# A change to a kernel

A Trainium2 kernel in raw Bass. Each change is traced through the code before it is run; then its result is given, and at the end why.

## The inputs

The reference program's inputs, by name, type and shape:

~~~text
x: float32 [4, 512, 512]
ctx_512: float32 [4, 512, 128]
mask_SxS2_bk1: bool [512, 512]
mask_BxS2_bf0: bool [4, 512]
L0_attn_W_qkv: float32 [512, 1536]
L0_attn_W_o: float32 [512, 512]
L0_xattn_Wq: float32 [128, 128]
L0_xattn_bq: float32 [128]
L0_xattn_Wk: float32 [128, 128]
L0_xattn_bk: float32 [128]
L0_ffn_rms_weight: float32 [512]
L0_ffn_router_w: float32 [512, 8]
L0_ffn_w_gate: float32 [8, 512, 256]
L0_ffn_w_up: float32 [8, 512, 256]
L0_ffn_w_down: float32 [8, 256, 512]
L0_ffn_sw_gate: float32 [512, 256]
L0_ffn_sw_up: float32 [512, 256]
L0_ffn_sw_down: float32 [256, 512]
~~~

## The kernel

This version passes the check below. Parts that the changes do not touch are left out, as marked.

~~~python
from contextlib import ExitStack
import numpy as np
import concourse.bass as bass
from concourse import mybir
F32 = mybir.dt.float32
F32R = mybir.dt.float32r
BF16 = mybir.dt.bfloat16
U8 = mybir.dt.uint8
ALU = mybir.AluOpType
ACT = mybir.ActivationFunctionType
AX_X = mybir.AxisListType.X
P = 128
B, S, D = 4, 512, 512
HEADS, HD = 16, 32
CTX = 128
NT = S // P
KT = D // P
GROUPS = 4
HPG = HEADS // GROUPS
E, FF = 8, 256
FT = FF // P
TILES = B * NT
TOP = 2
SLOT_TILES = (TOP * TILES * P + E * (P - 1)) // P
LN_EPS, RMS_EPS = 1e-5, 1e-6
ATT_SCALE = HD ** -0.5
X_SCALE = CTX ** -0.5
MASK = -1.5e38
LEAST = -1.0e37
MASKED = -1e30
ROW_ALIBI, ROW_MAX, ROW_END = 3 * HD, 3 * HD + 4, 3 * HD + 6
SM_PIECES = [(0, 0, 4), (1, 0, 2), (1, 2, 2)] + [(q, j, 1) for q in (2, 3) for j in range(HPG)]
N_SM = len(SM_PIECES) + 1
SM_GROUPS = ((0, 1, 2), (3, 4, 5), (6, 7, 8), (9, 10))
PROJ_PARTS = (range(0, KT // 2), range(KT // 2, KT))
ST_PIECES = ((0,), (1, 3), (2,))
N_ST = len(ST_PIECES) * HPG
P_AT = {0: 0, 1: 512, 3: 896, 2: 1024}
N_V, N_WO, N_CTX, N_PROJ, N_XT = NT, NT, 4, 2, NT
ZERO_PARTS = GROUPS
WK_START = N_XT + N_PROJ
WK_BEFORE = N_WO + N_CTX + GROUPS
WK_PER = N_V + GROUPS * N_PROJ + N_XT + WK_BEFORE
HI_PER = GROUPS * N_PROJ + N_XT
STACK_SP, STACK_POOL = 4 * HPG, 2 * HPG
def alibi_rows():
    slope = (2.0 ** (-8.0 / np.arange(1, HEADS + 1, dtype=np.float32))).astype(np.float32)
    hi = (slope.view(np.uint32) & np.uint32(0xFFFFF000)).view(np.float32)
    lo = slope - hi
    pos = np.arange(S, dtype=np.float32) - S // 2
    q = np.zeros((ROW_MAX - ROW_ALIBI, HEADS, S), np.float32)
    k = np.zeros((ROW_END - ROW_ALIBI, HEADS, S), np.float32)
    q[0], q[1], q[2], q[3] = hi[:, None], lo[:, None], pos, pos
    k[0], k[1], k[2], k[3] = pos, pos, -hi[:, None], -lo[:, None]
    k[4:] = 1.0
    return q, k
def raw(ap):
    return ap.bitcast(F32)
class Tick:
    def __init__(self, base=0):
        self.base, self.n = base, 0
    def up(self, k=1):
        self.n += k
        return self.base + self.n
    def now(self):
        return self.base + self.n
def nth(s, g):
    return s.b * (GROUPS // 2) + g // 2 + 1
class Step:
    def __init__(self, b, first=False, last=False, tail=False):
        self.b, self.first, self.last, self.tail = b, first, last, tail
        self.main = not tail
        self.before = not first
        self.wk_base = WK_START + b * WK_PER - (0 if first else WK_BEFORE) - (WK_START if tail else 0)
    def projects(self, g):
        return self.main and not (self.last and g == GROUPS - 1)
    def turns(self, g):
        return self.main and not self.last and g == GROUPS - 1
def over_batches(eng, body):
    body(Step(0, first=True))
    with eng.Fori(1, B - 1) as b:
        body(Step(b))
    body(Step(B - 1, last=True))
    body(Step(B, tail=True))
def attention_part(nc, io, x2_dram, mv_dram, slots_dram):
    with ExitStack() as st:
        sb = lambda name, shape, dt=F32: st.enter_context(nc.sbuf_tensor(name, shape, dt))
        banks = lambda name: [st.enter_context(nc.psum_tensor(f"{name}{i}", [P, 512], F32)) for i in range(2)]
        sem = lambda name: st.enter_context(nc.semaphore(name))
        pair = lambda name, shape: [sb(f"{name}_{p}", shape, F32R) for p in ("hi", "lo")]
        Wqk, Wv, Wo = pair("Wqk", [P, KT, 2 * D]), pair("Wv", [P, KT, D]), pair("Wo", [P, KT, D])
        XT = pair("XT", [P, KT, S])
        QS, KS = sb("QS", [P, 2, HPG, S], F32R), sb("KS", [P, 2, HPG, S], F32R)
        qT, kT = pair("qT", [P, S]), pair("kT", [P, S])
        V = sb("V", [P, NT, HEADS // 2, 3 * HD])
        PT = sb("PT", [P, 2, 1280])
        Yf, Sf = sb("Yf", [P, S]), sb("Sf", [P, S])
        Y = pair("Y", [P, GROUPS, S])
        NM = sb("NM", [P, HPG * NT])
        MT = pair("MT", [HPG * NT, P])
        XN = sb("XN", [P, 2, D])
        XL, XR = sb("XL", [P, NT, D]), sb("XR", [P, NT, D])
        Z, SC, AK = sb("Z", [P, D]), sb("SC", [P, D]), sb("AK", [P, D], BF16)
        CX = Z[:].rearrange("p (t c) -> p t c", t=NT)
        ctxT, qpT, kpT = sb("ctxT", [P, S]), sb("qpT", [P, S]), sb("kpT", [P, S])
        XW, XWT, bqk = sb("XW", [P, 2, P]), sb("XWT", [P, 2, P]), sb("bqk", [P, 2])
        AM, KM = sb("AM", [P, NT, S], BF16), sb("KM", [P, B, S], BF16)
        ident, identb = sb("ident", [P, P]), sb("identb", [P, P], BF16)
# ... lines 109 to 116 left out
        W_STAGE = [PT[:, :, :].rearrange("p a n -> p (a n)"), V[:, :, :, :].rearrange("p t m n -> p (t m n)")]
        AM_U8 = Yf[:].bitcast(U8).rearrange("p (t s) -> p t s", t=NT)
        KM_U8 = Sf[:].bitcast(U8).rearrange("p (t s) -> p t s", t=B)
        SM, ST, O, WK = banks("SM"), banks("ST"), banks("O"), banks("WK")
# ... lines 121 to 132 left out
        ones_ready = sem("ones_ready")
# ... lines 134 to 139 left out
        wk_ready, wk_free = sem("wk_ready"), sem("wk_free")
# ... lines 141 to 150 left out
            def tiles(dram, b):
                return dram[bass.ds(b, 1)].rearrange("o (t p) d -> p (o t) d", p=P)
# ... lines 153 to 168 left out
            def stack(wk_done, slot):
                sp.wait_ge(wk_free, wk_done)
                for j in range(HPG):
                    r = slice(HD * j, HD * j + HD)
                    sp.dma_start(raw(QS[0:HD, slot, j, :]), raw(qT[0][r, :])).then_inc(stack_in[slot], 16)
                    sp.dma_start(raw(QS[HD:2 * HD, slot, j, :]), raw(qT[0][r, :])).then_inc(stack_in[slot], 16)
                    sp.dma_start(raw(KS[0:HD, slot, j, :]), raw(kT[0][r, :])).then_inc(stack_in[slot], 16)
                    sp.dma_start(raw(KS[2 * HD:3 * HD, slot, j, :]), raw(kT[0][r, :])).then_inc(stack_in[slot], 16)
# ... lines 177 to 235 left out
            def rsqrt1(b):
                pool.wait_ge(stat1, b + 1)
                nc.gpsimd.tensor_tensor(rs1[:], rs1[:], mhalf[:], ALU.pow).then_inc(rs1_ready, 1)
            rsqrt1(0)
            def pause():
                if paused.n or not isinstance(paused.base, int) or paused.base:
                    pool.wait_ge(pool_s, paused.now())
                nc.gpsimd.tensor_tensor(idle[:, 0:1], mhalf[:, 0:1], mhalf[:, 0:1], ALU.mult).then_inc(pool_s, 1)
                paused.up()
            paused = Tick(0)
            def alibi(slot, heads):
                pool.dma_start(QS[ROW_ALIBI:ROW_MAX, slot, :, :], io["alq"][:, heads, :]).then_inc(alibi_in[slot], 16)
                pool.dma_start(KS[ROW_ALIBI:ROW_END, slot, :, :], io["alk"][:, heads, :]).then_inc(alibi_in[slot], 16)
            def stack(wk_done, slot):
                pool.wait_ge(wk_free, wk_done)
                pause()
                for j in range(HPG):
                    r = slice(HD * j, HD * j + HD)
                    pool.dma_start(raw(QS[2 * HD:3 * HD, slot, j, :]), raw(qT[1][r, :])).then_inc(stack_in2[slot], 16)
                    pool.dma_start(raw(KS[HD:2 * HD, slot, j, :]), raw(kT[1][r, :])).then_inc(stack_in2[slot], 16)
# ... lines 256 to 297 left out
        def _(pe):
            def three(out, pairs, start=True, stop=True):
                terms = [t for (ah, al), (bh, bl) in pairs for t in ((ah, bh), (ah, bl), (al, bh))]
                for i, (a, b) in enumerate(terms):
                    ins = nc.tensor.matmul(out, a, b, start=start and i == 0, stop=stop and i == len(terms) - 1,
                                           skip_group_check=True)
                return ins
            def item(wk, free=True):
                n = wk.up()
                if free:
                    pe.wait_ge(wk_free, n - 2)
                return WK[(wk.n - 1) % 2]
            def turn_x(wk, b, tiles, start=False):
                for t in tiles:
                    bank = item(wk, free=not (start and t < 2))
                    pe.wait_ge(xn_ready, b * NT + t + 1)
                    for k in range(KT):
                        ins = nc.tensor.transpose(bank[:, k * P:(k + 1) * P], XN[:, t % 2, k * P:(k + 1) * P], ident[:])
                    ins.then_inc(wk_ready, 1)
            def project(wk, g, i, ks=range(KT)):
                if g == 0 and i == 0:
                    pe.wait_ge(wk_free, wk.now())
                bank = item(wk) if ks[0] == 0 else WK[(wk.n - 1) % 2]
                c = slice(i * D + g * P, i * D + g * P + P)
                ins = three(bank[:], [((Wqk[0][:, k, c], Wqk[1][:, k, c]), (XT[0][:, k, :], XT[1][:, k, :])) for k in ks],
                            start=ks[0] == 0, stop=ks[-1] == KT - 1)
                if ks[-1] == KT - 1:
                    ins.then_inc(wk_ready, 1)
            def row_maxima(s, g, u, pieces):
                if pieces[0] == 0:
                    pe.wait_ge(stack_in[g % 2], nth(s, g) * STACK_SP * 16)
                    pe.wait_ge(stack_in2[g % 2], nth(s, g) * STACK_POOL * 16)
                    pe.wait_ge(alibi_in[g % 2], nth(s, g) * 2 * 16)
                for i in pieces:
                    q, j0, nj = SM_PIECES[i]
                    if not (s.first and g == 0 and i < 2):
                        pe.wait_ge(sm_free, u * N_SM + i - 1)
                    bank, w = SM[i % 2], (q + 1) * P
                    for n in range(nj):
                        nc.tensor.matmul(bank[:, n * w:(n + 1) * w], QS[0:ROW_MAX, g % 2, j0 + n, q * P:(q + 1) * P],
                                         KS[0:ROW_MAX, g % 2, j0 + n, 0:w], start=(n == 0), stop=False,
                                         skip_group_check=True)
                        ins = nc.tensor.matmul(bank[:, (n + 1) * w - P:(n + 1) * w], identb[:], causal[:],
                                               start=False, stop=True, skip_group_check=True)
                    ins.then_inc(sm_ready, 1)
            def turn_maxima(u):
                pe.wait_ge(sm_free, (u + 1) * N_SM - 1)
                nc.tensor.transpose(SM[(N_SM - 1) % 2][0:HPG * NT, 0:P], NM[:], ident[:]).then_inc(sm_ready, 1)
            def scores(s, g, u, j):
                for n, piece in enumerate(ST_PIECES):
# ... lines 348 to 360 left out
            def values(s, g, u, j):
# ... lines 362 to 365 left out
                if g == 0 and j == 0:
                    pe.wait_ge(wk_free, s.wk_base + N_V)
                    pe.wait_ge(ones_ready, 1)
                h = g * HPG + j
                a = HD * (h % 2)
# ... lines 371 to 381 left out
                project(wk, 0, i)
            def body(s):
                wk = Tick(s.wk_base)
                for g in range(GROUPS):
                    u = s.b * GROUPS + g
                    for n in range(len(SM_GROUPS) if s.main else 0):
                        row_maxima(s, g, u, SM_GROUPS[n])
                        if g == 0:
                            bank, c = item(wk), slice(n * P, (n + 1) * P)
                            three(bank[:], [((XT[0][:, k, c], XT[1][:, k, c]), (Wv[0][:, k, :], Wv[1][:, k, :]))
                                            for k in range(KT)]).then_inc(wk_ready, 1)
                        elif s.turns(g):
                            turn_x(wk, s.b + 1, (n,))
                        elif s.projects(g) and n < 3:
                            project(wk, g + 1, n // 2, PROJ_PARTS[n % 2])
                    if s.main:
                        turn_maxima(u)
                    if s.projects(g):
                        if g == 0 or s.turns(g):
                            project(wk, (g + 1) % GROUPS, 0)
# ... lines 402 to 409 left out
                    if g == 0 and s.before:
# ... lines 411 to 413 left out
                        for i in range(2):
                            ins = nc.tensor.transpose(bank[:, i * P:(i + 1) * P], XW[:, i, :], ident[:])
                        ins.then_inc(wk_ready, 1)
                        bank = item(wk)
                        pe.wait_ge(ctx_in, s.b * 16)
                        for t in range(NT):
                            ins = nc.tensor.transpose(bank[:, t * P:(t + 1) * P], CX[:, t, :], ident[:])
                        ins.then_inc(wk_ready, 1)
                        ctx_ready = wk.now()
                        pe.wait_ge(y_done, s.b * GROUPS)
# ... lines 424 to 454 left out
            def hi_x(wk):
                for t in range(NT):
                    act.wait_ge(wk_ready, wk.up())
                    nc.scalar.activation(XT[0][:, :, t * P:(t + 1) * P], WK[(wk.n - 1) % 2][:].rearrange(
                        "p (k n) -> p k n", k=KT), ACT.Copy).then_inc(hi_ready, 1)
            def hi_qk(wk, s=None, g=0):
                for i, (dst, scale) in enumerate(((qT[0], ATT_SCALE), (kT[0], 1.0))):
                    act.wait_ge(wk_ready, wk.up())
                    if i == 0 and s:
                        act.wait_ge(stack_in[g % 2], nth(s, g) * STACK_SP * 16)
                        act.wait_ge(stack_in2[g % 2], nth(s, g) * STACK_POOL * 16)
                    nc.scalar.activation(dst[:], WK[(wk.n - 1) % 2][:], ACT.Copy, scale=scale).then_inc(hi_ready, 1)
# ... lines 467 to 469 left out
            def exps(s, g, u, j):
                i = u * HPG + j
                for n, piece in enumerate(ST_PIECES):
                    m = j * len(ST_PIECES) + n
                    if n == 0 and not (s.first and g == 0 and j < 2):
                        act.wait_ge(o_ready, i - 1)
                    act.wait_ge(st_ready, u * N_ST + m + 1)
                    w = sum(S - kb * P for kb in piece)
                    at = P_AT[piece[0]]
                    nc.scalar.activation(PT[:, j % 2, at:at + w], ST[m % 2][:, 0:w], ACT.Exp).then_inc(p_ready, 1)
            def outputs(s, g, u, j):
                i, bank = u * HPG + j, O[j % 2]
                act.wait_ge(o_ready, i + 1)
                if j == 0 and not (s.first and g == 0):
                    act.wait_ge(y_done, u)
                r, odd = slice(j * HD, (j + 1) * HD), j % 2
                lower, upper = bank[0:HD, :], bank[HD:2 * HD, :]
                if s.first and g == 0 and j == 0:
                    act.wait_ge(mask_ready, B)
                nc.scalar.activation(Yf[r, :], upper if odd else lower, ACT.Copy)
                nc.scalar.activation(Sf[r, :], lower if odd else upper, ACT.Copy).then_inc(o_free, 1)
# ... lines 491 to 516 left out
        def _(dve):
            d = Tick(0)
            def pause():
                nc.vector.memset(idle[:, 1:2], 0.0)
            def statistics(b):
                dve.wait_ge(xl_in, (b + 1) * 16)
                for t in range(NT):
                    nc.vector.bn_stats(stats[:, t, :], XL[:, t, :]).then_inc(dv, 1)
                dve.wait_ge(dv, d.up(NT))
                pause()
                for t in range(NT):
                    nc.vector.bn_aggr(mv1[:, t, :], stats[:, t, :]).then_inc(dv, 1)
                dve.wait_ge(dv, d.up(NT))
                nc.vector.tensor_scalar(rs1[:], mv1[:, :, 1], LN_EPS, None, ALU.add).then_inc(stat1, 1)
            def normalise(b, t):
                nc.vector.tensor_scalar(XN[:, t % 2, :], XL[:, t, :], mv1[:, t, 0:1], rs1[:, t:t + 1],
                                        ALU.subtract, ALU.mult).then_inc(xn_ready, 1)
            def first_tiles(b):
                dve.wait_ge(rs1_ready, b + 1)
                normalise(b, 0)
                normalise(b, 1)
            def lo_x(wk, hi, b, tiles):
                for t in tiles:
                    dve.wait_ge(wk_ready, wk.up())
                    dve.wait_ge(hi_ready, hi.up())
                    c = slice(t * P, (t + 1) * P)
                    nc.vector.tensor_tensor(XT[1][:, :, c], WK[(wk.n - 1) % 2][:].rearrange("p (k n) -> p k n", k=KT),
                                            XT[0][:, :, c].bitcast(F32), ALU.subtract).then_inc(wk_free, 1)
                    if t + 2 < NT:
                        normalise(b, t + 2)
            def lo_qk(wk, hi):
                for i, (pr, scale) in enumerate(((qT, ATT_SCALE), (kT, 1.0))):
                    dve.wait_ge(wk_ready, wk.up())
                    dve.wait_ge(hi_ready, hi.up())
                    nc.vector.scalar_tensor_tensor(out=pr[1][:], in0=WK[(wk.n - 1) % 2][:], scalar=scale,
                                                   in1=pr[0][:].bitcast(F32), op0=ALU.mult,
                                                   op1=ALU.subtract).then_inc(wk_free, 1)
            statistics(0)
            for k in range(KT):
# ... lines 556 to 564 left out
            lo_qk(wk, hi)
            dve.wait_ge(am_in, 16)
            nc.vector.tensor_scalar(AM[:], AM_U8, MASK, None, ALU.mult).then_inc(sc_ready, 1)
            dve.wait_ge(km_in, 16 * B)
            for b in range(B):
                nc.vector.tensor_scalar(KM[:, b, :], KM_U8[:, b, :], MASK, None, ALU.mult).then_inc(mask_ready, 1)
            def maxima(s, g, u, pieces):
                for i in pieces:
                    q, j0, nj = SM_PIECES[i]
                    dve.wait_ge(sm_ready, u * N_SM + i + 1)
                    w = (q + 1) * P
                    c = slice(j0 * NT + q, (j0 + nj - 1) * NT + q + 1, NT)
                    nc.vector.tensor_reduce(NM[:, c], SM[i % 2][:, 0:nj * w].rearrange("p (j n) -> p j n", j=nj), AX_X,
                                            ALU.max, negate=True).then_inc(sm_free, 1)
            def split_maxima(s, g, u):
                dve.wait_ge(sm_ready, (u + 1) * N_SM)
                if g:
                    dve.wait_ge(mrow_in[(g - 1) % 2], nth(s, g - 1) * 2 * 16)
                elif not s.first:
                    dve.wait_ge(mrow_in[(g - 1) % 2], s.b * (GROUPS // 2) * 2 * 16)
                bank = SM[(N_SM - 1) % 2]
                nc.vector.tensor_copy(MT[0][:], bank[0:HPG * NT, 0:P]).then_inc(dv, 1)
                dve.wait_ge(dv, d.up())
                nc.vector.tensor_tensor(MT[1][:], bank[0:HPG * NT, 0:P], MT[0][:].bitcast(F32),
                                        ALU.subtract).then_inc(sm_free, 1)
            def finish_unit(u, g):
                dve.wait_ge(o_free, (u + 1) * HPG)
                nc.vector.reciprocal(Sf[:], Sf[:]).then_inc(dv, 1)
                dve.wait_ge(dv, d.up())
                nc.vector.tensor_tensor(Yf[:], Yf[:], Sf[:], ALU.mult).then_inc(dv, 1)
                dve.wait_ge(dv, d.up())
                nc.vector.tensor_copy(Y[0][:, g, :], Yf[:]).then_inc(dv, 1)
                dve.wait_ge(dv, d.up())
                nc.vector.tensor_tensor(Y[1][:, g, :], Yf[:], Y[0][:, g, :].bitcast(F32), ALU.subtract).then_inc(y_done, 1)
            def residual(wk, b):
                for t in range(NT):
                    dve.wait_ge(wk_ready, wk.up())
                    if t == 0:
                        dve.wait_ge(xr_in, (b + 1) * 16)
# ... lines 604 to 613 left out
            def turn_context(wk):
                dve.wait_ge(wk_ready, wk.up())
                nc.vector.tensor_copy(XWT[:], WK[(wk.n - 1) % 2][:, 0:2 * P].rearrange("p (a n) -> p a n", a=2)).then_inc(wk_free, 1)
                dve.wait_ge(wk_ready, wk.up())
                nc.vector.tensor_copy(ctxT[:], WK[(wk.n - 1) % 2][:]).then_inc(wk_free, 1)
            def context(wk):
                for i, dst in enumerate((qpT, kpT)):
                    dve.wait_ge(wk_ready, wk.up())
                    nc.vector.tensor_scalar(dst[:], WK[(wk.n - 1) % 2][:], bqk[:, i:i + 1], None, ALU.add).then_inc(wk_free, 1)
# ... lines 623 to 651 left out
            def body(s):
# ... lines 653 to 660 left out
                hi = Tick(HI_PER * s.b + WK_START)
                for g in range(GROUPS):
                    u = s.b * GROUPS + g
                    if s.turns(g):
                        first_tiles(s.b + 1)
                    for n in range(len(SM_GROUPS) if s.main else 0):
                        maxima(s, g, u, SM_GROUPS[n])
                        if g == 0:
                            dve.wait_ge(wk_ready, wk.up())
                            if s.first and n == 0:
                                dve.wait_ge(ones_ready, 1)
                            nc.vector.tensor_copy(V[:, n, :, :].rearrange("p m (c d) -> p m c d", c=3)[:, :, 0:3:2, :],
                                                  WK[(wk.n - 1) % 2][:].rearrange("p (m c d) -> p m c d", c=2, d=HD)
                                                  ).then_inc(wk_free, 1)
                        elif s.turns(g):
                            lo_x(wk, hi, s.b + 1, (n,))
                    if s.main:
                        split_maxima(s, g, u)
                    if s.projects(g):
                        lo_qk(wk, hi)
# ... lines 681 to 695 left out
            DV_PER = GROUPS * 3 + 2 * NT + 2 * NT + GROUPS + 3 * GROUPS
            start = d.base + d.n
            over_batches(dve, body)
def routing_constants():
    expert = np.arange(E, dtype=np.float32)
    full = np.arange(TILES, dtype=np.float32) * P
    before = (expert[None, :] < expert[:, None]).astype(np.float32)
    tile = np.arange(SLOT_TILES, dtype=np.float32)
    row = np.concatenate([expert, full, before.ravel(), tile])
    return np.ascontiguousarray(np.broadcast_to(row, (P, row.size)))
def router_and_shared(nc, io, x2_dram, mv_dram, slots_dram, HR, G, SL, EID, load_experts):
    with ExitStack() as st:
        sb = lambda name, shape, dt=F32: st.enter_context(nc.sbuf_tensor(name, shape, dt))
        bank = lambda name: st.enter_context(nc.psum_tensor(name, [P, 512], F32))
        sem = lambda name: st.enter_context(nc.semaphore(name))
        pair = lambda name, shape: [sb(f"{name}_{p}", shape, F32R) for p in ("hi", "lo")]
        WS, WSD, RW = pair("WS", [P, KT, 2 * FF]), pair("WSD", [P, FT, D]), pair("RW", [P, KT, E])
        HT = pair("HT", [P, KT, S])
        AT = pair("AT", [P, FT, S])
        XB = sb("XB", [P, NT, D])
        SG = sb("SG", [P, FT, S])
        rms = sb("rms_b", [P, D])
        RWf = sb("RWf", [P, KT, E])
        L = sb("L", [P, TILES, E])
        M8, I8, I8f = sb("M8", [P, TILES, E]), sb("I8", [P, TILES, E], mybir.dt.uint32), sb("I8f", [P, TILES, E])
        OH = [sb(f"OH{k}", [P, TILES, E]) for k in range(TOP)]
        OHb = sb("OHb", [P, TILES, E], BF16)
        RK, TMP = sb("RK", [P, TILES, E]), sb("TMP", [P, TILES, E])
# ... lines 724 to 731 left out
        ident, lower, ones = sb("ident2", [P, P]), sb("lower", [P, P], BF16), sb("ones2", [P, P], BF16)
# ... lines 733 to 735 left out
        WK = [bank(f"WKb{i}") for i in range(2)]
        GU = [bank(f"GUb{i}") for i in range(2 * FT)]
        LG = bank("LG")
        RB = bank("RB")
# ... lines 740 to 746 left out
        wk_ready, wk_free, hi_ready = sem("f_wk"), sem("f_wkf"), sem("f_hi")
# ... lines 748 to 750 left out
        scat = [sem(f"f_scat{b}") for b in range(B)]
        gu_ready, sg_ready, at0_ready, at_hi, at_ready = [sem(f"f_{n}") for n in ("gu", "sg", "at0", "at_hi", "at")]
        dv = sem("f_dv")
        block = st.enter_context(nc.Block())
        SPIECES = KT + FT
        ORDER = (B - 1,) + tuple(range(B - 1))
        def turned_at(n):
            return TILES + (n - 1) * 2 * NT
        def down_at(n):
            return TILES + n * 2 * NT + (NT if n < B - 1 else 0)
        @block.sync
        def _(sp):
            x2 = x2_dram.rearrange("b (t p) d -> b p t d", p=P)
            sp.dma_start(mv[:].rearrange("p (b t) c -> p b (t c)", b=B), mv_dram.rearrange("b p n -> p b n")).then_inc(mv_in, 16)
            sp.dma_start(HR[:, 0:NT, :], x2[0]).then_inc(x_in[0], 16)
            sp.dma_start(rms[:], io["rms"].rearrange("(a d) -> a d", a=1).broadcast_to([P, D])).then_inc(rms_in, 16)
            sp.dma_start(RWf[:], io["router"].rearrange("(k p) e -> p k e", p=P)).then_inc(rw_in, 16)
            for b in range(1, B):
                sp.dma_start(HR[:, b * NT:(b + 1) * NT, :], x2[b]).then_inc(x_in[b], 16)
            sp.dma_start(cst[:], io["cst"]).then_inc(c_in, 16)
            for k in range(SPIECES):
# ... lines 772 to 781 left out
            for n, b in enumerate(ORDER):
                for t in range(NT):
                    if n:
                        sp.wait_ge(wk_free, down_at(n - 1) + t + 1)
                    sp.dma_start(XB[:, t, :], x2[b][:, t, :]).then_inc(xb_in[t], 16)
                if n == 0:
                    load_experts(sp)
        @block.gpsimd
        def _(pool):
# ... lines 791 to 813 left out
            for b in ORDER:
                for t in range(b * NT, (b + 1) * NT):
                    for k in range(TOP):
                        pool.indirect_dma_start(out=slots_dram, out_offset=bass.IndirectOffsetOnAxis(ap=SL[k][:, t:t + 1], axis=0),
                                                in_=HR[:, t, :], in_offset=None).then_inc(scat[b], 16)
            for b in range(B):
                pool.wait_ge(scat[b], NT * TOP * 16)
        @block.tensor
        def _(pe):
            def three(out, pairs):
                terms = [t for (ah, al), (bh, bl) in pairs for t in ((ah, bh), (ah, bl), (al, bh))]
                for i, (a, b) in enumerate(terms):
                    ins = nc.tensor.matmul(out, a, b, start=(i == 0), stop=(i == len(terms) - 1))
                return ins
            pe.wait_ge(pc, 8)
            pe.wait_ge(w_lo, 1)
            def turn(i, at):
                pe.wait_ge(wk_free, at - 1)
                for k in range(KT):
                    ins = nc.tensor.transpose(WK[at % 2][:, k * P:(k + 1) * P], HR[:, i, k * P:(k + 1) * P], ident[:])
                ins.then_inc(wk_ready, 1)
            for i in range(TILES + 1):
                if i < TILES:
                    pe.wait_ge(h_ready, i + 1)
                    if i >= 2:
                        turn(i, i)
                    else:
                        for k in range(KT):
                            ins = nc.tensor.transpose(WK[i][:, k * P:(k + 1) * P], HR[:, i, k * P:(k + 1) * P], ident[:])
                        ins.then_inc(wk_ready, 1)
                if i:
                    pe.wait_ge(wk_free, i)
                    c = slice((i - 1) % NT * P, ((i - 1) % NT + 1) * P)
                    three(LG[:, (i - 1) * E:i * E], [((HT[0][:, k, c], HT[1][:, k, c]), (RW[0][:, k, :], RW[1][:, k, :]))
                                                     for k in range(KT)]).then_inc(lg_ready, 1)
            def ranks():
                pe.wait_ge(oh_ready, 1)
                nc.tensor.matmul(RB[:, 0:TILES * E], lower[:], OHb[:].rearrange("p t e -> p (t e)"), start=True, stop=False,
                                 skip_group_check=True)
                for t in range(TILES - 1):
                    n = TILES - 1 - t
                    nc.tensor.matmul(RB[:, (t + 1) * E:TILES * E].rearrange("p (t e) -> p t e", e=E), ones[:],
                                     OHb[:, t:t + 1, :].broadcast_to([P, n, E]), start=False, stop=(n == 1),
                                     skip_group_check=True)
                for t in range(TILES):
                    ins = nc.tensor.matmul(RB[:, TILES * E:(TILES + 1) * E], ones[:], OHb[:, t, :], start=(t == 0),
                                           stop=(t == TILES - 1), skip_group_check=True)
                ins.then_inc(rk_ready, 1)
            pe.wait_ge(w_lo, SPIECES + 1)
            for n, b in enumerate(ORDER):
                if n:
                    pe.wait_ge(wk_free, turned_at(n) + NT)
                for f in range(FT):
                    for i, c0 in enumerate((0, FF)):
                        if n:
                            pe.wait_ge(at0_ready, (n - 1) * FT + f + 1)
                        c = slice(c0 + f * P, c0 + (f + 1) * P)
                        three(GU[2 * f + i][:], [((WS[0][:, k, c], WS[1][:, k, c]), (HT[0][:, k, :], HT[1][:, k, :]))
                                                 for k in range(KT)]).then_inc(gu_ready, 1)
                if n == 0:
                    ranks()
                if n < B - 1:
                    for t in range(NT):
                        turn(ORDER[n + 1] * NT + t, turned_at(n + 1) + t)
                at = down_at(n)
                for t in range(NT):
                    pe.wait_ge(wk_free, at + t - 1)
                    if t == 0:
                        pe.wait_ge(at_ready, FT * (n + 1))
                    c = slice(t * P, (t + 1) * P)
                    three(WK[t % 2][:], [((AT[0][:, f, c], AT[1][:, f, c]), (WSD[0][:, f, :], WSD[1][:, f, :]))
                                         for f in range(FT)]).then_inc(wk_ready, 1)
        @block.scalar
        def _(act):
            act.wait_ge(rw_in, 16)
            nc.scalar.activation(RW[0][:], RWf[:], ACT.Copy).then_inc(w_hi, 1)
            def hi_w(k):
                act.wait_ge(w_in[k % 2], 32 * (k // 2 + 1) if k < KT else 32 * (KT // 2) + 16)
                dst = WS[0][:, k, :] if k < KT else WSD[0][:, k - KT, :]
                nc.scalar.activation(dst, SG[:, k % 2, :], ACT.Copy).then_inc(w_hi, 1)
            def hi_h(t, at):
                act.wait_ge(wk_ready, at + 1)
                nc.scalar.activation(HT[0][:, :, t * P:(t + 1) * P], WK[at % 2][:].rearrange("p (k n) -> p k n", k=KT),
                                     ACT.Copy).then_inc(hi_ready, 1)
            def scaled(i):
                act.wait_ge(h0_ready, i + 1)
                nc.scalar.activation(HR[:, i, :], HR[:, i, :], ACT.Copy, scale=rs[:, i:i + 1]).then_inc(h_ready, 1)
            act.wait_ge(rs_ready, 1)
            scaled(0)
            scaled(1)
            for i in range(TILES):
                if i >= NT:
                    act.wait_ge(lg_ready, i - NT + 1)
                hi_h(i % NT, i)
                if i + 2 < TILES:
                    scaled(i + 2)
                if i % 2 and i // 2 < SPIECES:
                    hi_w(i // 2)
            act.wait_ge(e2_in, 1)
            nc.scalar.activation(G[1][:], G[1][:], ACT.Exp).then_inc(e2_out, 1)
            for n in range(B):
                for f in range(FT):
                    act.wait_ge(gu_ready, (n * FT + f) * 2 + 1)
                    if n:
                        act.wait_ge(at_ready, (n - 1) * FT + f + 1)
                    nc.scalar.activation(SG[:, f, :], GU[2 * f][:], ACT.Silu).then_inc(sg_ready, 1)
                if n < B - 1:
                    act.wait_ge(gu_ready, (n + 1) * 2 * FT)
                    for t in range(NT):
                        hi_h(t, turned_at(n + 1) + t)
                for f in range(FT):
                    act.wait_ge(at0_ready, n * FT + f + 1)
                    if n and f == 0:
                        act.wait_ge(wk_ready, down_at(n - 1) + NT)
                    nc.scalar.activation(AT[0][:, f, :], SG[:, f, :], ACT.Copy).then_inc(at_hi, 1)
        @block.vector
        def _(dve):
            d = Tick(0)
            def lo_h(t, at, hi):
                dve.wait_ge(wk_ready, at + 1)
                dve.wait_ge(hi_ready, hi + 1)
                c = slice(t * P, (t + 1) * P)
                nc.vector.tensor_tensor(HT[1][:, :, c], WK[at % 2][:].rearrange("p (k n) -> p k n", k=KT),
                                        HT[0][:, :, c].bitcast(F32), ALU.subtract).then_inc(wk_free, 1)
            def lo_w(k):
                dve.wait_ge(w_hi, k + 2)
                pr, n = (WS, k) if k < KT else (WSD, k - KT)
                nc.vector.tensor_tensor(pr[1][:, n, :], SG[:, k % 2, :], pr[0][:, n, :].bitcast(F32), ALU.subtract).then_inc(w_lo, 1)
            def centred(i):
                if i % NT == 0:
                    dve.wait_ge(x_in[i // NT], 16)
                nc.vector.scalar_tensor_tensor(out=HR[:, i, :], in0=HR[:, i, :], scalar=mv[:, i, 0:1], in1=rms[:],
                                               op0=ALU.subtract, op1=ALU.mult).then_inc(h0_ready, 1)
# ... lines 947 to 949 left out
            dve.wait_ge(w_hi, 1)
            nc.vector.tensor_tensor(RW[1][:], RWf[:], RW[0][:].bitcast(F32), ALU.subtract).then_inc(w_lo, 1)
            for i in range(1, NT):
                centred(i)
# ... lines 954 to 959 left out
            dve.wait_ge(lg_ready, TILES)
            nc.vector.tensor_copy(L[:], LG[:, 0:TILES * E].rearrange("p (t e) -> p t e", e=E)).then_inc(dv, 1)
            dve.wait_ge(dv, d.up())
            for t in range(TILES):
                nc.vector.max(M8[:, t, :], L[:, t, :]).then_inc(dv, 1)
            dve.wait_ge(dv, d.up(TILES))
            for t in range(TILES):
# ... lines 967 to 1035 left out
def routed(nc, slots_dram, y_dram, WGU, WD, EID, w_in):
    with ExitStack() as st:
        sb = lambda name, shape, dt=F32: st.enter_context(nc.sbuf_tensor(name, shape, dt))
        banks = lambda name: [st.enter_context(nc.psum_tensor(f"{name}{i}", [P, 512], F32)) for i in range(2)]
        sem = lambda name: st.enter_context(nc.semaphore(name))
        XG, XT, YO = sb("XG", [P, 2, D]), sb("XTs", [P, 2, KT, P]), sb("YO", [P, 2, D])
        SGt, HH, HT = sb("SGt", [P, 2, FF]), sb("HH", [P, 2, FF]), sb("HTs", [P, 2, FT, P])
        ident = sb("ident3", [P, P])
        PX, PG, PH, PD = banks("PX"), banks("PG"), banks("PH"), banks("PD")
# ... lines 1045 to 1049 left out
        N = SLOT_TILES
        FIRST, PAIRS = 3, (N - 5) // 2
        LAST = FIRST + 2 * PAIRS
        rows = lambda dram, i: dram[bass.ds(i * P, P), :]
        def over_tiles(eng, step):
            for i in range(FIRST):
                step(i, i % 2)
            with eng.Fori(0, PAIRS) as p:
                step(FIRST + 2 * p, 1)
                step(FIRST + 1 + 2 * p, 0)
            for i in range(LAST, N + 1):
                step(i, i % 2)
# ... lines 1062 to 1065 left out
            def step(i, s):
                k = isinstance(i, int)
                if not (k and i < 1):
                    sp.wait_ge(yo_ready, i)
                    sp.dma_start(rows(y_dram, i - 1), YO[:, 1 - s, :]).then_inc(y_out[1 - s], 16)
                if not (k and i + 2 >= N):
                    sp.wait_ge(px_ready, i + 1)
                    sp.dma_start(XG[:, s, :], rows(slots_dram, i + 2)).then_inc(xg_in[s], 16)
# ... lines 1074 to 1077 left out
        def _(pool):
            nc.gpsimd.memset(ident[:], 0.0).then_inc(pc, 1)
            pool.wait_ge(pc, 1)
            nc.gpsimd.affine_select(out=ident[:], in_=ident[:], compare_op=ALU.not_equal, fill=1.0, base=0,
                                    pattern=[[-1, P]], channel_multiplier=1).then_inc(pc, 1)
        @block.tensor
        def _(pe):
            pe.wait_ge(pc, 2)
            pe.wait_ge(w_in, 16 * 3 * E)
            def turn(i, s, n_before):
                pe.wait_ge(xg_in[s], 16 * (n_before + 1))
                if not (isinstance(i, int) and i < 2):
                    pe.wait_ge(xt_ready, i - 1)
                for k in range(KT):
                    ins = nc.tensor.transpose(PX[s][:, k * P:(k + 1) * P], XG[:, s, k * P:(k + 1) * P], ident[:])
                ins.then_inc(px_ready, 1)
            turn(0, 0, 0)
            def step(i, s, e_before, of_parity):
# ... lines 1096 to 1099 left out
                    if not (k0 and i < 2):
                        pe.wait_ge(h_ready, i - 1)
                    for k in range(KT):
                        ins = nc.tensor.matmul(PG[s][:], XT[:, s, k, :], WGU[:, bass.ds(e, 1), k, :].rearrange("p o n -> p (o n)"),
                                               start=(k == 0), stop=(k == KT - 1))
                    ins.then_inc(gu_ready, 1)
                if not (k0 and i < 1):
                    pe.wait_ge(ht_ready, i)
                    if not (k0 and i < 3):
                        pe.wait_ge(yo_ready, i - 2)
                    for f in range(FT):
                        ins = nc.tensor.matmul(PD[1 - s][:], HT[:, 1 - s, f, :],
                                               WD[:, bass.ds(e_before, 1), f, :].rearrange("p o n -> p (o n)"),
                                               start=(f == 0), stop=(f == FT - 1))
                    ins.then_inc(pd_ready, 1)
                if not (k0 and i + 1 >= N):
                    turn(i + 1, 1 - s, of_parity)
                if not (k0 and i >= N):
                    pe.wait_ge(h_ready, i + 1)
                    for f in range(FT):
                        ins = nc.tensor.transpose(PH[s][:, f * P:(f + 1) * P], HH[:, s, f * P:(f + 1) * P], ident[:])
                    ins.then_inc(ph_ready, 1)
                return e
            def load(i):
                return nc.tensor.value_load(EID[0:1, i:i + 1] if isinstance(i, int) else EID[0:1, bass.ds(i, 1)],
                                            min_val=0, max_val=E - 1)
# ... lines 1126 to 1135 left out
        def _(act):
            def turned(i, s):
                act.wait_ge(px_ready, i + 1)
                if not (isinstance(i, int) and i < 2):
                    act.wait_ge(gu_ready, i - 1)
                nc.scalar.activation(XT[:, s, :, :], PX[s][:].rearrange("p (k n) -> p k n", k=KT), ACT.Copy).then_inc(xt_ready, 1)
            turned(0, 0)
            def step(i, s):
                k = isinstance(i, int)
                if not (k and i >= N):
                    act.wait_ge(gu_ready, i + 1)
                    if not (k and i < 2):
                        act.wait_ge(h_ready, i - 1)
                    nc.scalar.activation(SGt[:, s, :], PG[s][:, 0:FF], ACT.Silu).then_inc(sg_ready, 1)
                if not (k and i + 1 >= N):
                    turned(i + 1, 1 - s)
# ... lines 1152 to 1178 left out
def combine(nc, y_dram, out, ACC, G, SL):
    R = 4
    with ExitStack() as st:
        Y = [st.enter_context(nc.sbuf_tensor(f"Yc{k}", [P, R, D], F32)) for k in range(TOP)]
        y_in = [[st.enter_context(nc.semaphore(f"c_in{k}{r}")) for r in range(R)] for k in range(TOP)]
        a, done, o = [st.enter_context(nc.semaphore(f"c_{n}")) for n in ("a", "done", "o")]
        block = st.enter_context(nc.Block())
        @block.gpsimd
        def _(pool):
            for t in range(TILES):
                if t >= R:
                    pool.wait_ge(done, t - R + 1)
                for k in range(TOP):
                    pool.indirect_dma_start(out=Y[k][:, t % R, :], out_offset=None, in_=y_dram,
                                            in_offset=bass.IndirectOffsetOnAxis(ap=SL[k][:, t:t + 1], axis=0)
                                            ).then_inc(y_in[k][t % R], 16)
        @block.vector
        def _(dve):
            for t in range(TILES):
                for k in range(TOP):
                    dve.wait_ge(y_in[k][t % R], 16 * (t // R + 1))
                    if k:
                        dve.wait_ge(a, t + 1)
                    nc.vector.scalar_tensor_tensor(out=ACC[:, t, :], in0=Y[k][:, t % R, :], scalar=G[k][:, t:t + 1],
                                                   in1=ACC[:, t, :], op0=ALU.mult, op1=ALU.add).then_inc(done if k else a, 1)
        @block.sync
        def _(sp):
            ov = out.rearrange("b (t p) d -> (b t) p d", p=P)
            for t in range(TILES):
                sp.wait_ge(done, t + 1)
                sp.dma_start(ov[t], ACC[:, t, :]).then_inc(o, 16)
            sp.wait_ge(o, 16 * TILES)
def build(nc, io, out):
    x2 = nc.dram_tensor("x2_dram", [B, S, D], F32, kind="Internal").ap()
    slots = nc.dram_tensor("slots_dram", [SLOT_TILES * P, D], F32, kind="Internal").ap()
    y = nc.dram_tensor("y_dram", [SLOT_TILES * P, D], F32, kind="Internal").ap()
    mv = nc.dram_tensor("mv_dram", [B, P, NT * 2], F32, kind="Internal").ap()
    attention_part(nc, io, x2, mv, slots)
    with ExitStack() as st:
        sb = lambda name, shape, dt=F32: st.enter_context(nc.sbuf_tensor(name, shape, dt))
        HR = sb("HR", [P, TILES, D])
        G = [sb(f"G{k}", [P, TILES]) for k in range(TOP)]
        SL = [sb(f"SL{k}", [P, TILES], mybir.dt.int32) for k in range(TOP)]
        EID = sb("EID", [P, SLOT_TILES], mybir.dt.int32)
        WGU, WD = sb("WGU", [P, E, KT, 2 * FF]), sb("WDn", [P, E, FT, D])
        w_in = st.enter_context(nc.semaphore("exp_w_in"))
        def load_experts(sp):
            for e in range(E):
                sp.dma_start(WGU[:, e, :, 0:FF], io["wg"][e].rearrange("(k p) f -> p k f", p=P)).then_inc(w_in, 16)
                sp.dma_start(WGU[:, e, :, FF:2 * FF], io["wu"][e].rearrange("(k p) f -> p k f", p=P)).then_inc(w_in, 16)
                sp.dma_start(WD[:, e, :, :], io["wd"][e].rearrange("(f p) d -> p f d", p=P)).then_inc(w_in, 16)
# ... lines 1230 to 1232 left out
NAMES = {"x": "x", "ctx_512": "ctx", "mask_SxS2_bk1": "am", "mask_BxS2_bf0": "km", "L0_attn_W_qkv": "wqkv",
# ... lines 1234 to 1237 left out
def extra():
    return {"cst": routing_constants()}
def kernel(**inputs):
    import concourse.bacc as bacc
    from concourse.bass_utils import run_bass_kernel_spmd
    nc = bacc.Bacc("TRN2", target_bir_lowering=False, num_devices=1)
    alibi_q, alibi_k = alibi_rows()
    arrays = {NAMES[name]: np.ascontiguousarray(a) for name, a in inputs.items()}
    arrays.update(alq=alibi_q, alk=alibi_k, cst=routing_constants())
    io = {n: nc.dram_tensor(n, a.shape, mybir.dt.from_np(a.dtype), kind="ExternalInput").ap() for n, a in arrays.items()}
    out = nc.dram_tensor("out", (B, S, D), F32, kind="ExternalOutput").ap()
    build(nc, io, out)
    result = run_bass_kernel_spmd(nc, [arrays], core_ids=[0])
    return result.results[0]["out"]
~~~

## The check

Each version is built for the chip and then run in the instruction-level simulator with its race detector on. The run must end, and the outputs must be finite and agree with the reference within bounds. A version can fail by a data race, a semaphore race, a deadlock, NaN or inf, wrong values, a read of memory that it has not written, or a refusal by the build. The simulator fills memory that was never written with NaN and refuses most reads of bytes that still belong to an earlier tile.

## Change 1, to the kernel above

~~~diff
--- before.py
+++ after.py
@@ -323,6 +323,10 @@
                             start=ks[0] == 0, stop=ks[-1] == KT - 1)
                 if ks[-1] == KT - 1:
                     ins.then_inc(wk_ready, 1)
+            def token_values(wk, t):
+                bank, c = item(wk), slice(t * P, (t + 1) * P)
+                three(bank[:], [((XT[0][:, k, c], XT[1][:, k, c]), (Wv[0][:, k, :], Wv[1][:, k, :]))
+                                for k in range(KT)]).then_inc(wk_ready, 1)
             def row_maxima(s, g, u, pieces):
                 if pieces[0] == 0:
                     pe.wait_ge(stack_in[g % 2], nth(s, g) * STACK_SP * 16)
@@ -385,11 +389,12 @@
                 for g in range(GROUPS):
                     u = s.b * GROUPS + g
                     for n in range(len(SM_GROUPS) if s.main else 0):
+                        if s.first and g == 0 and n == 0:
+                            for t in range(NT):
+                                token_values(wk, t)
                         row_maxima(s, g, u, SM_GROUPS[n])
-                        if g == 0:
-                            bank, c = item(wk), slice(n * P, (n + 1) * P)
-                            three(bank[:], [((XT[0][:, k, c], XT[1][:, k, c]), (Wv[0][:, k, :], Wv[1][:, k, :]))
-                                            for k in range(KT)]).then_inc(wk_ready, 1)
+                        if g == 0 and not s.first:
+                            token_values(wk, n)
                         elif s.turns(g):
                             turn_x(wk, s.b + 1, (n,))
                         elif s.projects(g) and n < 3:
@@ -568,6 +573,11 @@
             dve.wait_ge(km_in, 16 * B)
             for b in range(B):
                 nc.vector.tensor_scalar(KM[:, b, :], KM_U8[:, b, :], MASK, None, ALU.mult).then_inc(mask_ready, 1)
+            def token_values(wk, t):
+                dve.wait_ge(wk_ready, wk.up())
+                nc.vector.tensor_copy(V[:, t, :, :].rearrange("p m (c d) -> p m c d", c=3)[:, :, 0:3:2, :],
+                                      WK[(wk.n - 1) % 2][:].rearrange("p (m c d) -> p m c d", c=2, d=HD)
+                                      ).then_inc(wk_free, 1)
             def maxima(s, g, u, pieces):
                 for i in pieces:
                     q, j0, nj = SM_PIECES[i]
@@ -664,14 +674,13 @@
                     if s.turns(g):
                         first_tiles(s.b + 1)
                     for n in range(len(SM_GROUPS) if s.main else 0):
+                        if s.first and g == 0 and n == 0:
+                            dve.wait_ge(ones_ready, 1)
+                            for t in range(NT):
+                                token_values(wk, t)
                         maxima(s, g, u, SM_GROUPS[n])
-                        if g == 0:
-                            dve.wait_ge(wk_ready, wk.up())
-                            if s.first and n == 0:
-                                dve.wait_ge(ones_ready, 1)
-                            nc.vector.tensor_copy(V[:, n, :, :].rearrange("p m (c d) -> p m c d", c=3)[:, :, 0:3:2, :],
-                                                  WK[(wk.n - 1) % 2][:].rearrange("p (m c d) -> p m c d", c=2, d=HD)
-                                                  ).then_inc(wk_free, 1)
+                        if g == 0 and not s.first:
+                            token_values(wk, n)
                         elif s.turns(g):
                             lo_x(wk, hi, s.b + 1, (n,))
                     if s.main:
@@ -754,6 +763,9 @@
         block = st.enter_context(nc.Block())
         SPIECES = KT + FT
         ORDER = (B - 1,) + tuple(range(B - 1))
+        RING, LAG = 2 * FT, 2
+        def work_bank(at):
+            return GU[at % RING] if at < TILES else WK[at % 2]
         def turned_at(n):
             return TILES + (n - 1) * 2 * NT
         def down_at(n):
@@ -828,23 +840,21 @@
             pe.wait_ge(pc, 8)
             pe.wait_ge(w_lo, 1)
             def turn(i, at):
-                pe.wait_ge(wk_free, at - 1)
+                bank = work_bank(at)
                 for k in range(KT):
-                    ins = nc.tensor.transpose(WK[at % 2][:, k * P:(k + 1) * P], HR[:, i, k * P:(k + 1) * P], ident[:])
+                    ins = nc.tensor.transpose(bank[:, k * P:(k + 1) * P], HR[:, i, k * P:(k + 1) * P], ident[:])
                 ins.then_inc(wk_ready, 1)
-            for i in range(TILES + 1):
+            for i in range(TILES + LAG):
                 if i < TILES:
                     pe.wait_ge(h_ready, i + 1)
-                    if i >= 2:
-                        turn(i, i)
-                    else:
-                        for k in range(KT):
-                            ins = nc.tensor.transpose(WK[i][:, k * P:(k + 1) * P], HR[:, i, k * P:(k + 1) * P], ident[:])
-                        ins.then_inc(wk_ready, 1)
-                if i:
-                    pe.wait_ge(wk_free, i)
-                    c = slice((i - 1) % NT * P, ((i - 1) % NT + 1) * P)
-                    three(LG[:, (i - 1) * E:i * E], [((HT[0][:, k, c], HT[1][:, k, c]), (RW[0][:, k, :], RW[1][:, k, :]))
+                    if i >= RING:
+                        pe.wait_ge(wk_free, i - RING + 1)
+                    turn(i, i)
+                if i >= LAG:
+                    j = i - LAG
+                    pe.wait_ge(wk_free, j + 1)
+                    c = slice(j % NT * P, (j % NT + 1) * P)
+                    three(LG[:, j * E:(j + 1) * E], [((HT[0][:, k, c], HT[1][:, k, c]), (RW[0][:, k, :], RW[1][:, k, :]))
                                                      for k in range(KT)]).then_inc(lg_ready, 1)
             def ranks():
                 pe.wait_ge(oh_ready, 1)
@@ -874,6 +884,7 @@
                     ranks()
                 if n < B - 1:
                     for t in range(NT):
+                        pe.wait_ge(wk_free, max(turned_at(n + 1) + t - 1, TILES))
                         turn(ORDER[n + 1] * NT + t, turned_at(n + 1) + t)
                 at = down_at(n)
                 for t in range(NT):
@@ -893,20 +904,20 @@
                 nc.scalar.activation(dst, SG[:, k % 2, :], ACT.Copy).then_inc(w_hi, 1)
             def hi_h(t, at):
                 act.wait_ge(wk_ready, at + 1)
-                nc.scalar.activation(HT[0][:, :, t * P:(t + 1) * P], WK[at % 2][:].rearrange("p (k n) -> p k n", k=KT),
+                nc.scalar.activation(HT[0][:, :, t * P:(t + 1) * P], work_bank(at)[:].rearrange("p (k n) -> p k n", k=KT),
                                      ACT.Copy).then_inc(hi_ready, 1)
             def scaled(i):
                 act.wait_ge(h0_ready, i + 1)
                 nc.scalar.activation(HR[:, i, :], HR[:, i, :], ACT.Copy, scale=rs[:, i:i + 1]).then_inc(h_ready, 1)
             act.wait_ge(rs_ready, 1)
-            scaled(0)
-            scaled(1)
+            for i in range(3):
+                scaled(i)
             for i in range(TILES):
                 if i >= NT:
                     act.wait_ge(lg_ready, i - NT + 1)
                 hi_h(i % NT, i)
-                if i + 2 < TILES:
-                    scaled(i + 2)
+                if i + 3 < TILES:
+                    scaled(i + 3)
                 if i % 2 and i // 2 < SPIECES:
                     hi_w(i // 2)
             act.wait_ge(e2_in, 1)
@@ -933,7 +944,7 @@
                 dve.wait_ge(wk_ready, at + 1)
                 dve.wait_ge(hi_ready, hi + 1)
                 c = slice(t * P, (t + 1) * P)
-                nc.vector.tensor_tensor(HT[1][:, :, c], WK[at % 2][:].rearrange("p (k n) -> p k n", k=KT),
+                nc.vector.tensor_tensor(HT[1][:, :, c], work_bank(at)[:].rearrange("p (k n) -> p k n", k=KT),
                                         HT[0][:, :, c].bitcast(F32), ALU.subtract).then_inc(wk_free, 1)
             def lo_w(k):
                 dve.wait_ge(w_hi, k + 2)
@@ -1103,6 +1114,8 @@
                         ins = nc.tensor.matmul(PG[s][:], XT[:, s, k, :], WGU[:, bass.ds(e, 1), k, :].rearrange("p o n -> p (o n)"),
                                                start=(k == 0), stop=(k == KT - 1))
                     ins.then_inc(gu_ready, 1)
+                if not (k0 and i + 1 >= N):
+                    turn(i + 1, 1 - s, of_parity)
                 if not (k0 and i < 1):
                     pe.wait_ge(ht_ready, i)
                     if not (k0 and i < 3):
@@ -1112,8 +1125,6 @@
                                                WD[:, bass.ds(e_before, 1), f, :].rearrange("p o n -> p (o n)"),
                                                start=(f == 0), stop=(f == FT - 1))
                     ins.then_inc(pd_ready, 1)
-                if not (k0 and i + 1 >= N):
-                    turn(i + 1, 1 - s, of_parity)
                 if not (k0 and i >= N):
                     pe.wait_ge(h_ready, i + 1)
                     for f in range(FT):
~~~

### Trace

1. The diff, hunk by hunk.
- PE `token_values`: the V projection as a function; `WK`, `wk_free`, `wk_ready`.
- PE `body`: for `s.first`, g=0, four projections move before `row_maxima`.
- DVE `token_values`: copy from `WK` into `V`.
- DVE `body`: the same move; the `ones_ready` wait goes first.
- Router: `RING`=4, `LAG`=2; `work_bank(at)` is `GU[at % 4]` for at<16, else `WK[at % 2]`.
- Router PE: `turn` loses its wait; the loop runs to 17; `LG` matmuls lag two tiles.
- A `wk_free` wait `max(turned_at(n + 1) + t - 1, TILES)` before later turns.
- ACT: `hi_h` reads `work_bank`; `scaled` runs three ahead.
- DVE `lo_h` reads `work_bank`.
- `routed` PE: `turn(i + 1, ...)` moves before the `PD` matmuls.

2. Attention counts. `WK_START`=6, so `s.wk_base`=6 on the first step. PE items 7 to 10 wait `wk_free` ≥ 5, 6, 7, 8 and use banks `WK[(wk.n - 1) % 2]` = 0, 1, 0, 1. DVE waits `wk_ready` ≥ 7 to 10 with the same banks and raises `wk_free` to 10. Can PE stall? Item 9 needs DVE's copy of item 7, which needs `ones_ready` and the mask conversions ahead of it. Those preceded the first copy before the change too. The copies no longer depend on `sm_ready`, so the chain is shorter. The counts per step are unchanged: four items in g=0.

3. Does the first step now fall into an `elif`? With `s.first` and g=0, `if g == 0 and not s.first` is false. `s.turns(0)` needs g=3, so it is false. `s.projects(0)` is `self.main and not (self.last and g == GROUPS - 1)`, which is true, and n<3 holds for n=0, 1, 2. PE now runs `project(wk, g + 1, n // 2, PROJ_PARTS[n % 2])` in the first step's g=0, which the old `if g == 0` shielded. DVE has no such branch.
- n=0: `project(wk, 1, 0, range(0, 2))`: `item` gives 11, waits `wk_free` ≥ 9, bank 0, no increment.
- n=1: ks 2, 3, bank 0, `wk_ready` becomes 11.
- n=2: i=1, ks 0, 1: item 12, waits `wk_free` ≥ 10, bank 1, no increment.
- After `turn_maxima`: `if g == 0 or s.turns(g): project(wk, 1, 0)` takes item 13, waits `wk_free` ≥ 11, bank `WK[(7 - 1) % 2]` = 0.

4. Does the wait for 11 hang? DVE after `split_maxima` runs `lo_qk`: it waits `wk_ready` ≥ 11 (met at n=1) and `hi_ready`, which `hi_qk` raises after `wk_ready` ≥ 11 and the `stack_in` waits. DVE reads bank 0, which holds the q projection for group 1, and `wk_free` becomes 11. PE proceeds. So the first q is right and there is no hang here.

5. The next item. PE's item 13 writes q of group 1 again into bank 0, all ks, and raises `wk_ready` to 12. Its wait `wk_free` ≥ 11 orders it after DVE's read of bank 0, and through `hi_ready` after ACT's. DVE's and ACT's second trip (i=1, k) wait `wk_ready` ≥ 12 and read `WK[(6 - 1) % 2]` = bank 1 on DVE's tick. Bank 1 holds item 12: the k projection over ks 0 and 1 only, a group left with `stop=False`. The Trainium skill, PSUM — Partial Sum Buffer, says matmuls start and complete in program order, so item 12 is complete when 12 arrives, and it allows a synchronised read of a partial sum. `kT` for group 1 therefore receives half the contraction.

6. What follows lies in left-out lines of `body` (402 to 409), and the k projection's form for g=0 is not printed. The printed counts still fix this much: PE's tick is at 13 where `wk_ready` is 12, two items ahead of the consumers' plan and one ahead in increments.
- If k follows as a new item 14, it waits `wk_free` ≥ 12, which DVE's read of bank 1 gives, and raises `wk_ready` to 13 in bank 1.
- In g=1, item 15 waits `wk_free` ≥ 13. DVE gives 13 only in g=1's `lo_qk`, after `maxima` for all of g=1 and `split_maxima`, which needs `sm_ready` ≥ 2·`N_SM` = 24.
- PE reaches item 15 at n=0 of g=1, directly after `row_maxima(SM_GROUPS[0])`, so `sm_ready` stands at 12+3 = 15. DVE's `maxima` for piece 3 waits `sm_ready` ≥ 16.
- PE waits on DVE and DVE on PE: a cycle.

7. Does the cycle depend on the unseen form? The old plan had PE at tick 12 after g=0 (four V items, q, k) with `wk_free` reaching 12, and g=1's first item 13 waiting for 11. The new PE tick is 14 after g=0 because two extra `item` calls were added and none removed, so the wait is 13. DVE's printed lines give at most 12 before g=1's `lo_qk`; `first_tiles` and `lo_x` need g=3, and the context work needs `s.before`, false here. The cycle holds on every schedule.

8. A race before the stall? The extra `wk_ready` increment leaves the value at 13. Should the wait at 12 be met by different increments? PE raises 13 only after `wk_free` ≥ 12, which follows both consumers' waits. The SP `stack` waits on `wk_free` values that still follow `lo_qk`. Bank 0's second q is never read. Every access is ordered; the half-summed `kT` is finite, and the scores of group 1 are not exponentiated before the stall, since `scores` for g=1 follows `turn_maxima`. A simulator check on reading an open group is not described; `three` passes `skip_group_check=True`.

9. Router, briefly. Tile i writes `GU[i % 4]` after `wk_free` ≥ i−3, the `lo_h` of tile i−4. `LG` j waits `wk_free` ≥ j+1. `hi_h` for i≥4 waits `lg_ready` ≥ i−3, issued at PE trip i−2, before turn i. The first gate matmul into `GU` follows `wk_free` ≥ 16 at trip 17. Later waits are 16, 16, 17, 18 for at=16 to 19, bank `WK[at % 2]`, sound. `scaled(i + 3)` needs `centred(i + 3)`; the DVE loop that issues it is left out.

10. `routed`: `turn(i + 1)` waits `xg_in` for tile i+1, loaded in SP step i−1 after `yo_ready` ≥ i−1, which comes from the `PD` group of PE step i−1, and `px_ready` ≥ i. Both precede the new position. `xt_ready` ≥ i protects `PX`.

11. Weighing. The first fault is the wrong `kT` of step 5, which the check would see only in outputs. The run should not end: steps 6 and 7 give a certain cycle in batch 0, g=1, PE at `wk_free` ≥ 13 and DVE at `sm_ready` ≥ 16. The forecast is a deadlock.

Verdict before the run: it deadlocks (chance of passing: 3 in 100).

### Result

The version deadlocked.

~~~text
DeadlockException: Deadlock detected!
simulate(): machine quiescent with 49 timeline(s) still parked — deadlock:
  core 0 I-1045: parked on SemWait { wait: SyncWait { sync_type: semaphore, id: 133, ant_name: Some("wk_free"), wait_mode: sem_ge_imm, wait_value: Some(13), wait_reg: None }, receive_overhead_ns: 29 }
  core 0 I-1065: parked on DeviceA
~~~

## Trying a fix

Steps 3, 6 and 7 found this. The message's only complete line, I-1045 parked on `wk_free` ≥ 13, matches PE's item 15 there; the next line is cut at `DeviceA`. The repair can keep the first step's g=0 out of PE's `elif` arms; DVE's twin branch selects nothing there.

~~~diff
--- before.py
+++ after.py
@@ -394,6 +394,7 @@
                                 token_values(wk, t)
                         row_maxima(s, g, u, SM_GROUPS[n])
-                        if g == 0 and not s.first:
-                            token_values(wk, n)
+                        if g == 0:
+                            if not s.first:
+                                token_values(wk, n)
                         elif s.turns(g):
                             turn_x(wk, s.b + 1, (n,))
~~~

PE now takes four V items, q and k in the first g=0, so its tick ends at 12 and the next item waits `wk_free` ≥ 11, which `lo_qk` has given. No half-summed bank is read. The moved V projections may rest on a `Wv` or staging wait in left-out lines, and the router and `routed` edits run for the first time. Their printed counts agree, so a pass is likely. Chance of passing: 86 in 100.

The patched version passed the check.

The pass confirms that the nested test removes the deadlock, with the router and `routed` hunks in place but none run alone; a chip was not tried. It cures the fault and gives up no part of the change. The cause's item 15 and the forecast's tick of 12 rest on the k projection in left-out lines. Putting the `s.first` exclusion on the `s.projects(g)` arm at g=0 would serve equally.

## Why change 1 failed

The rule comes from the code: `item` waits for `n - 2`, so PE's `item` calls must match DVE's `wk_free` increments one for one. Before the change, the plain `if g == 0` caught every g=0 trip, and `project` in the loop was never reached there.

A chip would hang too (not run): the Trainium skill, Debugging Trainium Hangs, names unsatisfiable semaphore waits as a cause.

The trace in hindsight. Step 3 found the fall-through and steps 6 and 7 the cycle. Step 2's closing claim that the counts per step are unchanged is false for PE: it holds for the four V items and for DVE, but PE takes two more items in the first step's g=0.

Steps 6 and 7 rested on the left-out k projection taking one item; `WK_PER`, with `N_PROJ` = 2 items a group, supports that. The value 13 shows that `wk_free` stopped short of 13 and, by `item`'s `n - 2`, that item 15 waits, not which projection that item is. Step 2 also rested on left-out producers of `ones_ready`, step 8 on left-out `stack` arguments, step 9 on the left-out `centred` loop.

No race or open-group check stopped the failing run first, which settles step 8's doubt in the simulator. Its sentence that bank 0's second q is never read does not follow from the printed lines. If k is item 14, its increment also meets ACT's next `wk_ready` wait, for 13, and that trip of `hi_qk` reads bank 0. Whether ACT reaches it before the stall rests on its left-out body. Such a read would still be ordered after item 13's matmuls, but it would put group 1's q where group 2's belongs. Step 5's half-summed `kT` comes from the same branch and is absent in the patched version, whose pass also bears out steps 9 and 10 there.

To carry over. When a condition is added to the first arm of an `if`/`elif` chain, run the newly excluded case through every later arm on each engine. Then recount producer items against consumer increments of the shared semaphore for that case.
